# A change to a kernel

A Trainium2 kernel in Tile for eight cores. Each change is traced through the code before it is run; then its result is given, and at the end why.

## The inputs

From the reference program:

~~~python
kernel_name = 'mk_flamingo_gated_d1_seqx_r8_45d129'
~~~

The reference program's inputs, by name, type and shape, before any split over the cores:

~~~text
x: bfloat16 [2, 256, 256]
ctx_512: bfloat16 [2, 512, 64]
g_xattn: bfloat16 [1]
g_ffn: bfloat16 [1]
L0_xattn_Wq: bfloat16 [2048, 256]
L0_xattn_w_kc_q: bfloat16 [16, 128, 192]
L0_xattn_w_kc_kv: bfloat16 [16, 128, 64]
L0_xattn_W_qr: bfloat16 [16, 192, 64]
L0_xattn_W_kr: bfloat16 [16, 64, 64]
L0_xattn_Wo: bfloat16 [256, 2048]
L0_ffn_gate_w: bfloat16 [64, 256]
L0_ffn_gu_w: bfloat16 [64, 128, 256]
L0_ffn_dp_w: bfloat16 [64, 256, 64]
L0_ffn_sh_gate_w: bfloat16 [64, 256]
L0_ffn_sh_up_w: bfloat16 [64, 256]
L0_ffn_sh_down_w: bfloat16 [256, 64]
L0_ffn_sh_gate1_w: bfloat16 [1, 256]
~~~

## The kernel

This version passes the check below.

~~~python
import numpy as np
from concourse import mybir
from concourse.masks import make_identity
AF = mybir.ActivationFunctionType
ALU = mybir.AluOpType
AX = mybir.AxisListType
BF = mybir.dt.bfloat16
F32 = mybir.dt.float32
ALL = ("core_a", "core_b", "hbm")
def input_shard_spec():
    return {
        "x": ("core_a", ("core_b", "hbm"), None),
        "ctx_512": ("core_a", None, None),
        "L0_xattn_Wq": (ALL, None),
        "L0_xattn_w_kc_q": (ALL, None, None),
        "L0_xattn_w_kc_kv": (ALL, None, None),
        "L0_xattn_W_qr": (ALL, None, None),
        "L0_xattn_W_kr": (ALL, None, None),
        "L0_xattn_Wo": (None, ALL),
        "L0_ffn_gu_w": (ALL, None, None),
        "L0_ffn_dp_w": (ALL, None, None),
    }
def rope_table():
    d = np.arange(0, 64, 2, dtype=np.float32)
    inv = 1.0 / 10000.0 ** (d / 64)
    t = np.arange(512, dtype=np.float32)
    fr = t[:, None] * inv[None, :].astype(np.float32)
    sin, cos = np.sin(fr), np.cos(fr)
    sin[:, :16] *= -1.0
    tab = np.stack([cos.reshape(128, 4, 32), sin.reshape(128, 4, 32)], axis=1)
    return np.ascontiguousarray(tab.astype(np.float32)).reshape(128, 256)
ENG = mybir.EngineType
def kernel(tc, ins, outs):
    nc = tc.nc
    tab_d = nc.inline_tensor(rope_table(), name="rope_tab")
    with tc.sbuf_pool(name="sb", bufs=1) as sb, tc.psum_pool(name="ps", bufs=1) as ps:
        with tc.manual_schedule(engines={ENG.PE, ENG.DVE, ENG.Activation, ENG.Pool, ENG.SP}):
            body(tc, nc, ins, outs[0], tab_d, sb, ps)
def body(tc, nc, ins, out, tab_d, sb, ps):
    V, A, G, T = nc.vector, nc.scalar, nc.gpsimd, nc.tensor
    mm = T.matmul
    def S(shape, dt, name):
        return sb.tile(shape, dt, name=name)
    cnt = [0]
    def P(bank, shape=(128, 512), dt=F32):
        cnt[0] += 1
        return ps.tile(list(shape), dt, tag=f"b{bank}", bufs=1, name=f"p{bank}_{cnt[0]}")
    x_own = S([64, 260], BF, "x_own")
    ctx = S([128, 4, 64], BF, "ctx")
    tab = S([128, 2, 4, 32], F32, "tab")
    wq = S([128, 2, 256], BF, "wq")
    wkq = S([128, 2, 192], BF, "wkq")
    wkv = S([128, 2, 64], BF, "wkv")
    wqr = S([96, 2, 2, 64], BF, "wqr")
    wkr = S([64, 2, 64], BF, "wkr")
    wo = S([128, 2, 256], BF, "wo")
    s1 = S([128, 256], BF, "s1")
    s2 = S([65, 256], BF, "s2")
    shd = S([128, 2, 64], BF, "shd")
    guw = S([128, 8, 256], BF, "guw")
    dpw = S([128, 2, 8, 64], BF, "dpw")
    gx = S([128, 2], BF, "gx")
    D1, D2 = nc.sync.dma_start, nc.scalar.dma_start
    A.preload_act_table_set("natural_log_exp_and_others")
    D1(out=x_own[:, 0:256], in_=ins["x"][0])
    D2(out=wqr[:], in_=ins["L0_xattn_W_qr"][:].rearrange("h (c p) r -> p h c r", c=2))
    D1(out=wkr[:], in_=ins["L0_xattn_W_kr"][:].rearrange("h d r -> d h r"))
    D2(out=wkq[:], in_=ins["L0_xattn_w_kc_q"][:].rearrange("h k q -> k h q"))
    D1(out=wq[:], in_=ins["L0_xattn_Wq"][:].rearrange("(h k) d -> k h d", h=2))
    D2(out=ctx[:], in_=ins["ctx_512"][0].rearrange("(p j) d -> p j d", j=4))
    D1(out=tab[:].rearrange("p a j d -> p (a j d)"), in_=tab_d[:])
    D1(out=wo[:], in_=ins["L0_xattn_Wo"][:].rearrange("(c n) k -> n c k", c=2))
    D1(out=gx[:, 0:1], in_=ins["g_xattn"][:].unsqueeze(0).to_broadcast([128, 1]))
    D1(out=gx[:, 1:2], in_=ins["g_ffn"][:].unsqueeze(0).to_broadcast([128, 1]))
    for k in range(2):
        D1(out=guw[:, 4 * k:4 * k + 4], in_=ins["L0_ffn_gu_w"][4 * k:4 * k + 4].rearrange("e i d -> i e d"))
    D1(out=wkv[:], in_=ins["L0_xattn_w_kc_kv"][:].rearrange("h k d -> k h d"))
    D1(out=s1[0:64, :], in_=ins["L0_ffn_gate_w"][:])
    D1(out=s1[64:128, :], in_=ins["L0_ffn_sh_gate_w"][:])
    D1(out=s2[0:64, :], in_=ins["L0_ffn_sh_up_w"][:])
    D1(out=s2[64:65, :], in_=ins["L0_ffn_sh_gate1_w"][:])
    D1(out=shd[:], in_=ins["L0_ffn_sh_down_w"][:].rearrange("(c p) i -> p c i", c=2))
    for c in range(2):
        D1(out=dpw[:, c], in_=ins["L0_ffn_dp_w"][:, 128 * c:128 * c + 128, :].rearrange("e p i -> p e i"))
    ident = S([128, 128], BF, "ident")
    ident2 = S([128, 64], BF, "ident2")
    ones = S([128, 128], BF, "ones")
    sel = S([128, 4, 128], BF, "sel")
    selt = S([128, 3, 128], BF, "selt")
    perm = S([64, 128], BF, "perm")
    i16 = S([128, 16], BF, "i16")
    eps = S([128, 1], F32, "eps")
    wtr = S([128, 8, 64], BF, "wtr")
    q0 = S([128, 8, 64], BF, "q0")
    q1 = S([128, 8, 64], BF, "q1")
    ka0 = S([128, 4, 128], BF, "ka0")
    ka1 = S([128, 4, 128], BF, "ka1")
    kv = S([128, 4, 132], BF, "kv")
    dum = S([128, 512], BF, "dum")
    xnT_all = S([128, 8, 2, 64], BF, "xnT_all")
    o_all = S([128, 8, 260], BF, "o_all")
    xn1T_all = S([128, 8, 2, 64], BF, "xn1T_all")
    rec = S([128, 4, 256], BF, "rec")
    fin_all = [S([48, 8, 256], BF, "fin_all0"), S([16, 8, 256], BF, "fin_all1")]
    V.memset(dum[:], 0.0)
    V.memset(eps[:], 1e-5)
    V.memset(x_own[:, 256:260], 0.0)
    make_identity(nc, ident[:])
    def dummy(n, cols=512, bank=7):
        pd = P(bank)
        for _ in range(n):
            mm(pd[:, 0:cols], dum[:, 0:128], dum[:, 0:cols], start=True, stop=True)
    with tc.collective(
        replica_groups=[list(range(8))],
        shared_outs=[xnT_all[:], o_all[:], xn1T_all[:], rec[:], fin_all[0][:], fin_all[1][:], q0[0:64], q1[64:128], wtr[0:8]],
        sems=10,
    ) as cc:
        sems = cc.sems
        bc = cc.remote_dma_broadcast_einops
        G.memset(ka0[64:128], 1.0)
        G.memset(ka1[0:64], 1.0)
        G.memset(kv[:, :, 128:129], 1.0)
        G.memset(ones[:], 1.0 / 256)
        G.memset(wtr[:], 0.0)
        dummy(7)
        st = S([64, 6], F32, "st")
        ag = S([64, 2], F32, "ag")
        lv = S([64, 2], F32, "lv")
        V.bn_stats(st[:], x_own[:, 0:256])
        V.bn_aggr(ag[:], st[:])
        A.activation(lv[:, 0:1], ag[:, 1:2], AF.Ln, bias=eps[0:64])
        A.activation(lv[:, 1:2], lv[:, 0:1], AF.Exp, scale=-0.5)
        xc = S([64, 256], BF, "xc")
        V.tensor_scalar(xc[:], x_own[:, 0:256], ag[:, 0:1], None, op0=ALU.subtract)
        dg = S([64, 64], BF, "dg")
        V.tensor_scalar(dg[:], ident[0:64, 0:64], lv[:, 1:2], None, op0=ALU.mult)
        wT = S([64, 512], BF, "wT")
        pw = P(2, (64, 512), BF)
        for h in range(2):
            for c in range(2):
                T.transpose(pw[:, 192 * h + 96 * c:192 * h + 96 * c + 96], wqr[:, h, c, :], ident[0:96, 0:96])
        for h in range(2):
            T.transpose(pw[:, 384 + 64 * h:448 + 64 * h], wkr[:, h, :], ident[0:64, 0:64])
        pt = P(6, (128, 2, 64))
        for c in range(2):
            mm(pt[:, c], xc[:, 128 * c:128 * c + 128], dg[:], start=True, stop=True)
        xT = S([128, 2, 64], BF, "xT")
        A.copy(wT[:], pw[:])
        V.tensor_copy(xT[:], pt[:])
        bc(xnT_all[:], xT[:], remote_sem=sems[0], repeat="R p c t -> S p R c t")
        r1 = S([128, 4, 64], F32, "r1")
        r2 = S([128, 4, 64], F32, "r2")
        def pairs(ap):
            return ap.rearrange("p j (a b) -> p j a b", b=2)
        def dup(ap, n):
            return ap.unsqueeze(3).to_broadcast([128, 4, n, 2])
        G.tensor_tensor(pairs(r1[:]), pairs(ctx[:]), dup(tab[:, 0], 32), op=ALU.mult)
        G.tensor_tensor(i16[:], ident[:, 0:16], ident[:, 16:32], op=ALU.add)
        for k in range(2, 8):
            G.tensor_tensor(i16[:], i16[:], ident[:, 16 * k:16 * k + 16], op=ALU.add)
        G.memset(selt[:], 0.0)
        for t in range(3):
            G.tensor_copy(selt[:, t, 16 * t:16 * t + 16], i16[:])
        t1 = S([96, 2, 2, 256], BF, "t1")
        p1 = [P(0, (96, 2, 256)), P(1, (96, 2, 256))]
        for h in range(2):
            for c in range(2):
                mm(p1[h][:, c], wkq[:, h, 96 * c:96 * c + 96], wq[:, h, :], start=True, stop=True)
        p2 = P(3, (96, 2, 2, 64))
        for h in range(2):
            for c in range(2):
                mm(p2[:, h, c], wT[:, 192 * h + 96 * c:192 * h + 96 * c + 96], wT[:, 384 + 64 * h:448 + 64 * h], start=True, stop=True)
        bcw = S([96, 2, 2, 64], BF, "bcw")
        A.copy(t1[:, 0], p1[0][:])
        V.tensor_copy(t1[:, 1], p1[1][:])
        A.copy(bcw[:], p2[:])
        V.tensor_tensor(pairs(r2[:, :, 0:32]), pairs(ctx[:, :, 32:64]), dup(tab[:, 1, :, 0:16], 16), op=ALU.mult)
        V.tensor_tensor(pairs(r2[:, :, 32:64]), pairs(ctx[:, :, 0:32]), dup(tab[:, 1, :, 16:32], 16), op=ALU.mult)
        p3 = [P(4, (128, 2, 64)), P(5, (128, 2, 64))]
        mh = S([128, 2, 128], BF, "mh")
        for c in range(2):
            for h in range(2):
                for k in range(2):
                    mm(p3[c][:, h], t1[:, h, k, 128 * c:128 * c + 128], bcw[:, h, k, :], start=(k == 0), stop=(k == 1))
        A.copy(mh[:, 0].rearrange("p (h k) -> p h k", h=2), p3[0][:])
        V.tensor_copy(mh[:, 1].rearrange("p (h k) -> p h k", h=2), p3[1][:])
        V.tensor_tensor(kv[:, :, 0:64], r1[:], r2[:], op=ALU.add)
        V.tensor_copy(kv[:, :, 64:128], kv[:, :, 0:64])
        cc.wait_inc(sems[0], 16, acquire=[xnT_all[:]])
        pqs = [P(0, (128, 4, 64)), P(1, (128, 4, 64))]
        for k in range(2):
            for c in range(2):
                mm(pqs[k][:], mh[:, c, :], xnT_all[:, 4 * k:4 * k + 4, c, :], start=(c == 0), stop=(c == 1))
        qs = S([128, 8, 64], BF, "qs")
        V.tensor_copy(qs[:, 0:4], pqs[0][:])
        A.copy(qs[:, 4:8], pqs[1][:])
        bc(q0[0:64], qs[0:64], remote_sem=sems[1], rearrange="R p S t -> S p R t")
        bc(q1[64:128], qs[64:128], remote_sem=sems[2], rearrange="R p S t -> S p R t")
        G.tensor_tensor(ident2[:], ident[:, 0:64], ident[:, 64:128], op=ALU.add)
        pkv = P(2, (128, 4, 128), BF)
        for j in range(4):
            T.transpose(pkv[:, j], kv[:, j, 0:128], ident[:])
        V.tensor_copy(ka0[0:64], pkv[0:64])
        A.copy(ka1[64:128], pkv[64:128])
        ga = S([128, 12], F32, "ga")
        tg = S([128, 4], F32, "tg")
        A.activation(ga[:, 0:2], gx[:], AF.Abs)
        A.activation(ga[:, 2:4], ga[:, 0:2], AF.Exp, scale=-2.0)
        A.activation(ga[:, 4:6], gx[:], AF.Sign)
        A.activation(ga[:, 6:8], ga[:, 2:4], AF.Ln, bias=1.0)
        A.activation(ga[:, 8:10], ga[:, 6:8], AF.Exp, scale=-1.0)
        G.tensor_tensor(ga[:, 10:12], ga[:, 2:4], ga[:, 4:6], op=ALU.mult)
        G.tensor_tensor(ga[:, 10:12], ga[:, 4:6], ga[:, 10:12], op=ALU.subtract)
        G.tensor_tensor(tg[:, 0:2], ga[:, 10:12], ga[:, 8:10], op=ALU.mult)
        G.tensor_scalar(tg[:, 2:3], tg[:, 1:2], 0.5, None, op0=ALU.mult)
        po = P(3, (128, 2, 2, 128), BF)
        pm = P(6, (128, 2))
        for h in range(2):
            for c in range(2):
                T.transpose(po[:, h, c], wo[:, c, 128 * h:128 * h + 128], ident[:])
            for c in range(2):
                mm(pm[:, h:h + 1], wo[:, c, 128 * h:128 * h + 128], ones[:, 0:1], start=(c == 0), stop=(c == 1))
        woT = S([128, 2, 260], BF, "woT")
        wom = S([128, 2], F32, "wom")
        V.tensor_copy(wom[:], pm[:])
        V.tensor_copy(woT[:, :, 256:257], wom[:].unsqueeze(2))
        for h in range(2):
            V.tensor_scalar(woT[:, h, 0:256], po[:, h].rearrange("p c n -> p (c n)"), wom[:, h:h + 1], None, op0=ALU.subtract)
        guT = S([128, 4, 2, 2, 128], BF, "guT")
        dT = S([128, 4, 2, 128], BF, "dT")
        ws = S([128, 2, 193], BF, "ws")
        shdT = S([64, 2, 128], BF, "shdT")
        def prep_gu(p, bank, eng):
            pw = P(bank, (128, 2, 2, 128), BF)
            for e in range(2):
                for c in range(2):
                    T.transpose(pw[:, e, c], guw[:, 2 * p + e, 128 * c:128 * c + 128], ident[:])
            if eng is None:
                return pw
            eng(guT[:, p].rearrange("p c g (e i) -> p e (c g) i", e=2), pw[:].rearrange("p e c (g i) -> p e (c g) i", g=2))
        def prep_d(c, bank, eng):
            pw = P(bank, (128, 4, 128), BF)
            for p in range(4):
                T.transpose(pw[:, p], dpw[:, c, 2 * p:2 * p + 2, :].rearrange("p e i -> p (e i)"), ident[:])
            eng(dT[:, :, c, :], pw[:])
        def prep_s(bank):
            pw = P(bank, (128, 1024), BF)
            for c in range(2):
                T.transpose(pw[:, 256 * c:256 * c + 128], s1[:, 128 * c:128 * c + 128], ident[:])
                T.transpose(pw[:, 256 * c + 128:256 * c + 193], s2[:, 128 * c:128 * c + 128], ident[0:65, 0:65])
                T.transpose(pw[0:64, 512 + 128 * c:640 + 128 * c], shd[:, c, :], ident[:])
            return pw
        prep_gu(0, 5, A.copy)
        cc.wait_inc(sems[1], 16, acquire=[q0[0:64]])
        cc.wait_inc(sems[2], 16, acquire=[q1[64:128]])
        nm = S([128, 8], F32, "nm")
        ctxn = S([128, 4, 2, 64], BF, "ctxn")
        ctxT = S([128, 4, 128], BF, "ctxT")
        ex = S([128, 4, 2, 4, 128], BF, "ex")
        def scores(r):
            pa = P(r % 3)
            mm(pa[64:128], q0[0:64, r, :], ka0[0:64].rearrange("p j l -> p (j l)"), start=True, stop=True)
            mm(pa[0:64], q1[64:128, r, :], ka1[64:128].rearrange("p j l -> p (j l)"), start=True, stop=True)
            V.tensor_reduce(nm[:, r:r + 1], pa[:], axis=AX.X, op=ALU.max, negate=True)
        def diag(g):
            rs = slice(2 * g, 2 * g + 2)
            (V if g == 3 else G).tensor_tensor(
                q0[64:128, rs], ident2[64:128].unsqueeze(1).to_broadcast([64, 2, 64]),
                nm[64:128, rs].unsqueeze(2).to_broadcast([64, 2, 64]), op=ALU.mult)
            G.tensor_tensor(q1[0:64, rs], ident2[0:64].unsqueeze(1).to_broadcast([64, 2, 64]),
                            nm[0:64, rs].unsqueeze(2).to_broadcast([64, 2, 64]), op=ALU.mult)
        def expo(g):
            for h, (q, ka) in enumerate(((q0, ka0), (q1, ka1))):
                pb = P(((3, 4), (3, 4), (0, 3), (1, 4))[g][h], (128, 4, 128))
                for j in range(4):
                    mm(pb[:, j], ka[:, j, :], q[:, 2 * g:2 * g + 2, :].rearrange("p r t -> p (r t)"), start=True, stop=True)
                A.activation(ex[:, g, h], pb[:], AF.Exp)
        pcs = {}
        def pv(g):
            pc = P((5, 7, 0, 3)[g], (128, 2, 65))
            pcs[g] = pc
            for h in range(2):
                for j in range(4):
                    mm(pc[:, h], ex[:, g, h, j, :], kv[:, j, 64:129], start=(j == 0), stop=(j == 3))
        def norm(g):
            pc = pcs[g]
            ri = S([128, 2], F32, f"ri{g}")
            V.reciprocal(ri[:], pc[:, :, 64])
            V.tensor_tensor(ctxn[:, g], pc[:, :, 0:64], ri[:].unsqueeze(2).to_broadcast([128, 2, 64]), op=ALU.mult)
        def oproj(gs, bank):
            n = len(gs)
            pct = P(bank, (128, n, 128), BF)
            for i, g in enumerate(gs):
                T.transpose(pct[:, i], ctxn[:, g].rearrange("p h d -> p (h d)"), ident[:])
            V.tensor_copy(ctxT[:, gs[0]:gs[0] + n], pct[:])
        def cols(r):
            return ctxT[:, r // 2, 64 * (r % 2):64 * (r % 2) + 64]
        def oproj2(g):
            for r in (2 * g, 2 * g + 1):
                for c in range(2):
                    mm(pxT[:, c], o_all[:, r, 128 * c:128 * c + 128], cols(r), start=False, stop=(r == 7 and c == 1))
        def resid(g):
            for r in (2 * g, 2 * g + 1):
                mm(px[:], cols(r), o_all[:, r, 0:257], start=False, stop=(r == 7))
        scores(0)
        scores(1)
        po2 = P(4, (128, 257))
        for h in range(2):
            mm(po2[64 * h:64 * h + 64, :], wkv[:, h, :], woT[:, h, 0:257], start=True, stop=True)
        osb = S([128, 260], BF, "osb")
        G.memset(osb[:, 256:260], 0.0)
        A.activation(osb[:, 0:257], po2[:], AF.Copy, scale=tg[:, 0:1])
        bc(o_all[:], osb[:], remote_sem=sems[3], repeat="R p f -> S p R f")
        diag(0)
        scores(2)
        prep_gu(1, 6, A.copy)
        scores(3)
        diag(1)
        scores(4)
        scores(5)
        diag(2)
        expo(0)
        scores(6)
        scores(7)
        diag(3)
        expo(1)
        expo(2)
        pv(0)
        pv(1)
        norm(0)
        norm(1)
        expo(3)
        pxT = P(6, (128, 2, 64))
        for c in range(2):
            mm(pxT[:, c], xc[:, 128 * c:128 * c + 128], ident[0:64, 0:64], start=(c == 0), stop=False)
        pv(2)
        oproj((0, 1), 2)
        norm(2)
        cc.wait_inc(sems[3], 16, acquire=[o_all[:]])
        pv(3)
        norm(3)
        oproj((2,), 1)
        oproj2(0)
        oproj2(1)
        px = P(7, (64, 257))
        mm(px[:], ident[0:64, 0:64], x_own[:, 0:257], start=True, stop=False)
        oproj((3,), 2)
        oproj2(2)
        oproj2(3)
        resid(0)
        resid(1)
        G.memset(perm[:], 0.0)
        G.tensor_copy(perm[:, 0:16], ident[0:64, 48:64])
        G.memset(sel[:], 0.0)
        for p in range(4):
            G.tensor_copy(
                sel[0:8, p, :].rearrange("p (e i) -> p e i", e=2),
                ident[0:8, 2 * p:2 * p + 2].unsqueeze(2).to_broadcast([8, 2, 64]),
            )
        sq = S([128, 2, 64], BF, "sq")
        A.activation(sq[:], pxT[:], AF.Square)
        pvr = P(5, (128, 64))
        for c in range(2):
            mm(pvr[:], ones[:], sq[:, c], start=(c == 0), stop=(c == 1))
        lv2 = S([128, 2, 64], F32, "lv2")
        A.activation(lv2[:, 0], pvr[:], AF.Ln, bias=eps[:])
        A.activation(lv2[:, 1], lv2[:, 0], AF.Exp, scale=-0.5)
        pws = prep_s(1)
        A.copy(ws[:], pws[:, 0:512].rearrange("p (c n) -> p c n", c=2)[:, :, 0:193])
        xn1T = S([128, 2, 64], BF, "xn1T")
        V.tensor_tensor(xn1T[:], pxT[:], lv2[:, 1].unsqueeze(1).to_broadcast([128, 2, 64]), op=ALU.mult)
        bc(xn1T_all[:], xn1T[:], remote_sem=sems[4], repeat="R p c t -> S p R c t")
        prep_gu(2, 3, V.tensor_copy)
        prep_d(0, 0, A.copy)
        pr = P(5, (64, 193))
        for c in range(2):
            mm(pr[:], xn1T[:, c, :], ws[:, c, :], start=(c == 0), stop=(c == 1))
        pw3 = prep_gu(3, 4, None)
        resid(2)
        resid(3)
        t8 = S([64, 8], F32, "t8")
        V.max(t8[:], pr[:, 0:64])
        nmx = S([64, 1], F32, "nmx")
        V.tensor_scalar(nmx[:], t8[:, 0:1], -1.0, None, op0=ALU.mult)
        xm = S([64, 1], F32, "xm")
        V.tensor_copy(xm[:], px[:, 256:257])
        V.tensor_copy(shdT[:].rearrange("p c n -> p (c n)"), pws[0:64, 512:768])
        V.tensor_copy(guT[:, 3].rearrange("p c g (e i) -> p e (c g) i", e=2), pw3[:].rearrange("p e c (g i) -> p e (c g) i", g=2))
        le = S([64, 64], F32, "le")
        A.activation(le[:], pr[:, 0:64], AF.Exp, bias=nmx[:])
        A.preload_act_table_set("silu_and_others")
        wu = S([64, 64], F32, "wu")
        wsum = S([64, 2], F32, "wsum")
        V.scalar_tensor_tensor(wu[:], pr[:, 0:64], t8[:, 7:8], le[:], op0=ALU.is_ge, op1=ALU.mult, accum_out=wsum[:, 0:1])
        V.reciprocal(wsum[:, 1:2], wsum[:, 0:1])
        wn = S([64, 64], BF, "wn")
        V.tensor_scalar(wn[:], wu[:], wsum[:, 1:2], tg[0:64, 1:2], op0=ALU.mult, op1=ALU.mult)
        prep_d(1, 3, V.tensor_copy)
        dummy(1, 512, 0)
        cc.wait_inc(sems[4], 16, acquire=[xn1T_all[:]])
        xv = xn1T_all[:].rearrange("p r c (t i) -> p c t r i", t=4)
        wv = wtr[:].rearrange("p r (t i) -> p t r i", t=4)
        its, iws, sgs, pds, pus, wbs = {}, {}, {}, {}, {}, {}
        part = S([128, 4, 256], BF, "part")
        TS = (slice(0, 3), slice(3, 4))
        NT = (3, 1)
        def flat(ap):
            return ap.rearrange("p t r i -> p (t r i)")
        def gate(f, p):
            pg = P(p % 2, (128, NT[f], 8, 16))
            for c in range(2):
                mm(pg[:], guT[:, p, c, 0, :], xv[:, c, TS[f]], start=(c == 0), stop=(c == 1))
            sgs[f, p] = S([128, 128 * NT[f]], BF, f"sg{f}{p}")
            A.activation(sgs[f, p][:], flat(pg[:]), AF.Silu)
        def up(f, p, mul=True):
            pu = P(2 + p % 2, (128, NT[f], 8, 16))
            for c in range(2):
                mm(pu[:], guT[:, p, c, 1, :], xv[:, c, TS[f]], start=(c == 0), stop=(c == 1))
            pus[f, p] = pu
            if mul:
                upm(f, p)
        def upm(f, p):
            its[f, p] = S([128, 128 * NT[f]], BF, f"it{f}{p}")
            V.tensor_tensor(its[f, p][:], flat(pus[f, p][:]), sgs[f, p][:], op=ALU.mult)
        def wgt(f, p):
            pwb = P(4 + p % 2, (128, NT[f], 8, 16))
            mm(pwb[:], sel[:, p, :], wv[:, TS[f]], start=True, stop=True)
            wbs[f, p] = S([128, 128 * NT[f]], BF, f"wb{f}{p}")
            A.copy(wbs[f, p][:], flat(pwb[:]))
        def iw(f, p):
            iws[f, p] = S([128, 128 * NT[f]], BF, f"iw{f}{p}")
            V.tensor_tensor(iws[f, p][:], its[f, p][:], wbs[f, p][:], op=ALU.mult)
        def down(f, p):
            d = dT[:, p].rearrange("p c n -> p (c n)")
            if f == 0:
                if p == 0:
                    pds[0] = [P(6, (128, 2, 256)), P(7, (128, 256))]
                for t in range(3):
                    o = pds[0][0][:, t] if t < 2 else pds[0][1][:]
                    mm(o, iws[0, p][:, 128 * t:128 * t + 128], d, start=(p == 0 and t != 1), stop=(p == 3 and t != 0))
            else:
                if p == 0:
                    pds[1] = [P(0, (128, 128)), P(5, (128, 128))]
                for k in range(2):
                    mm(pds[1][k][:], iws[1, p], d[:, 128 * k:128 * k + 128], start=(p == 0), stop=(p == 3))
        def send(f):
            if f == 0:
                A.copy(part[:, 0:2], pds[0][0][:])
                V.tensor_copy(part[:, 2], pds[0][1][:])
            else:
                V.tensor_copy(part[:, 3, 0:128], pds[1][0][:])
                A.copy(part[:, 3, 128:256], pds[1][1][:])
            bc(rec[:, TS[f]], part[:, TS[f]], remote_sem=sems[6 + f],
               rearrange="R (S i) t f -> S (R i) t f", sizes={"S": 8})
        pfs = {}
        def base(f):
            if f == 0:
                pfs[0] = [P(1, (128, 256))]
            else:
                pfs[1] = [P(3, (128, 256))]
            n = 256 // len(pfs[f])
            for k, pf in enumerate(pfs[f]):
                cs = slice(n * k, n * k + n)
                mm(pf[:], ident[0:64, :] if f == 0 else perm[:], x1[:, cs], start=True, stop=False)
                mm(pf[:], shiT[:, 48 * f:48 * f + 128], shdT[:].rearrange("p c n -> p (c n)")[:, cs], start=False, stop=False)
        def combine(f):
            cc.wait_inc(sems[6 + f], 16, acquire=[rec[:, TS[f]]])
            n = 256 // len(pfs[f])
            rows = 16 * NT[f]
            fin = S([rows, 256], BF, f"fin{f}")
            for k, pf in enumerate(pfs[f]):
                cs = slice(n * k, n * k + n)
                for t in range(NT[f]):
                    mm(pf[:], selt[:, t, :], rec[:, 3 * f + t, cs], start=False, stop=(t == NT[f] - 1))
            for k, pf in enumerate(pfs[f]):
                cs = slice(n * k, n * k + n)
                A.copy(fin[:, cs], pf[0:rows])
            bc(fin_all[f][:], fin[:], remote_sem=sems[8 + f], repeat="R p f -> S p R f")
        def gate1():
            pg = P(0, (128, 4, 128))
            for p in range(4):
                for c in range(2):
                    mm(pg[:, p].rearrange("p (r i) -> p r i", i=16), guT[:, p, c, 0, :], xn1T_all[:, :, c, 48:64], start=(c == 0), stop=(c == 1))
            sgs[1] = S([128, 4, 128], BF, "sg1")
            A.activation(sgs[1][:], pg[:], AF.Silu)
        def wgt1():
            pwb = P(4, (128, 4, 128))
            for p in range(4):
                mm(pwb[:, p].rearrange("p (r i) -> p r i", i=16), sel[:, p, :], wtr[:, :, 48:64], start=True, stop=True)
            wbs[1] = S([128, 4, 128], BF, "wb1")
            A.copy(wbs[1][:], pwb[:])
        def up1():
            pu = P(2, (128, 4, 128))
            for p in range(4):
                for c in range(2):
                    mm(pu[:, p].rearrange("p (r i) -> p r i", i=16), guT[:, p, c, 1, :], xn1T_all[:, :, c, 48:64], start=(c == 0), stop=(c == 1))
            it = S([128, 4, 128], BF, "it1")
            w = S([128, 4, 128], BF, "iw1")
            for k in range(2):
                V.tensor_tensor(it[:, 2 * k:2 * k + 2], pu[:, 2 * k:2 * k + 2], sgs[1][:, 2 * k:2 * k + 2], op=ALU.mult)
            for k in range(2):
                V.tensor_tensor(w[:, 2 * k:2 * k + 2], it[:, 2 * k:2 * k + 2], wbs[1][:, 2 * k:2 * k + 2], op=ALU.mult)
            for p in range(4):
                iws[1, p] = w[:, p]
        gate(0, 0)
        pwt = P(4, (64, 64), BF)
        T.transpose(pwt[:], wn[:], ident[0:64, 0:64])
        up(0, 0, False)
        wts = S([64, 64], BF, "wts")
        V.tensor_copy(wts[:], pwt[:])
        bc(wtr[0:8], wts[:], remote_sem=sems[5], rearrange="R (S e) t -> S e R t", sizes={"S": 8})
        upm(0, 0)
        x1 = S([64, 256], BF, "x1")
        A.activation(x1[:], px[:, 0:256], AF.Identity, bias=xm[:])
        gate(0, 1)
        up(0, 1)
        shs = S([64, 64], BF, "shs")
        sm = S([64, 2], F32, "sm")
        A.activation(shs[:], pr[:, 64:128], AF.Silu)
        A.activation(sm[:, 0:1], pr[:, 192:193], AF.Tanh, scale=0.5)
        A.activation(sm[:, 1:2], sm[:, 0:1], AF.Identity, bias=tg[0:64, 2:3], scale=tg[0:64, 2:3])
        gate(0, 2)
        up(0, 2)
        cc.wait_inc(sems[5], 16, acquire=[wtr[0:8]])
        wgt(0, 0)
        iw(0, 0)
        shi = S([64, 64], BF, "shi")
        V.scalar_tensor_tensor(shi[:], pr[:, 128:192], sm[:, 1:2], shs[:], op0=ALU.mult, op1=ALU.mult)
        gate(0, 3)
        up(0, 3)
        wgt(0, 1)
        iw(0, 1)
        wgt(0, 2)
        iw(0, 2)
        down(0, 0)
        wgt(0, 3)
        iw(0, 3)
        psi = P(3, (64, 64), BF)
        T.transpose(psi[:], shi[:], ident[0:64, 0:64])
        shiT = S([64, 176], BF, "shiT")
        G.memset(shiT[:, 64:176], 0.0)
        V.tensor_copy(shiT[:, 0:64], psi[:])
        gate1()
        down(0, 1)
        down(0, 2)
        down(0, 3)
        send(0)
        wgt1()
        up1()
        base(0)
        base(1)
        for p in range(4):
            down(1, p)
        send(1)
        combine(0)
        combine(1)
        for f in range(2):
            cc.wait_inc(sems[8 + f], 16, acquire=[fin_all[f][:]])
    ov = out[:, :, :].rearrange("b (r t) d -> t (b r) d", t=64)
    nc.scalar.dma_start(out=ov[0:48], in_=fin_all[0][:])
    nc.sync.dma_start(out=ov[48:64], in_=fin_all[1][:])
~~~

## The check

Each version is built for the chip and then run in the instruction-level simulator with its race detector on. The run must end, and the outputs must be finite and agree with the reference within bounds. A version can fail by a data race, a semaphore race, a deadlock, NaN or inf, wrong values, a read of memory that it has not written, or a refusal by the build. The simulator fills memory that was never written with NaN and refuses most reads of bytes that still belong to an earlier tile. Tile gives a tile its slot at its first write; tiles of one tag take their slots in the order in which the code first writes them, while other ready work may be reordered; a deadlock over slots is found when the kernel is built.

## Change 1, to the kernel above

~~~diff
--- before.py
+++ after.py
@@ -242,13 +242,19 @@
             pw = P(bank, (128, 4, 128), BF)
             for p in range(4):
                 T.transpose(pw[:, p], dpw[:, c, 2 * p:2 * p + 2, :].rearrange("p e i -> p (e i)"), ident[:])
+            if eng is None:
+                return pw
             eng(dT[:, :, c, :], pw[:])
         def prep_s(bank):
-            pw = P(bank, (128, 1024), BF)
+            pw = P(bank, (128, 512), BF)
             for c in range(2):
                 T.transpose(pw[:, 256 * c:256 * c + 128], s1[:, 128 * c:128 * c + 128], ident[:])
                 T.transpose(pw[:, 256 * c + 128:256 * c + 193], s2[:, 128 * c:128 * c + 128], ident[0:65, 0:65])
-                T.transpose(pw[0:64, 512 + 128 * c:640 + 128 * c], shd[:, c, :], ident[:])
+            V.tensor_copy(ws[:], pw[:].rearrange("p (c n) -> p c n", c=2)[:, :, 0:193])
+        def prep_sd(bank):
+            pw = P(bank, (64, 256), BF)
+            for c in range(2):
+                T.transpose(pw[:, 128 * c:128 * c + 128], shd[:, c, :], ident[:])
             return pw
         prep_gu(0, 5, A.copy)
         cc.wait_inc(sems[1], 16, acquire=[q0[0:64]])
@@ -347,8 +353,6 @@
         oproj((3,), 2)
         oproj2(2)
         oproj2(3)
-        resid(0)
-        resid(1)
         G.memset(perm[:], 0.0)
         G.tensor_copy(perm[:, 0:16], ident[0:64, 48:64])
         G.memset(sel[:], 0.0)
@@ -359,32 +363,31 @@
             )
         sq = S([128, 2, 64], BF, "sq")
         A.activation(sq[:], pxT[:], AF.Square)
+        prep_s(1)
         pvr = P(5, (128, 64))
         for c in range(2):
             mm(pvr[:], ones[:], sq[:, c], start=(c == 0), stop=(c == 1))
         lv2 = S([128, 2, 64], F32, "lv2")
         A.activation(lv2[:, 0], pvr[:], AF.Ln, bias=eps[:])
         A.activation(lv2[:, 1], lv2[:, 0], AF.Exp, scale=-0.5)
-        pws = prep_s(1)
-        A.copy(ws[:], pws[:, 0:512].rearrange("p (c n) -> p c n", c=2)[:, :, 0:193])
         xn1T = S([128, 2, 64], BF, "xn1T")
         V.tensor_tensor(xn1T[:], pxT[:], lv2[:, 1].unsqueeze(1).to_broadcast([128, 2, 64]), op=ALU.mult)
         bc(xn1T_all[:], xn1T[:], remote_sem=sems[4], repeat="R p c t -> S p R c t")
         prep_gu(2, 3, V.tensor_copy)
         prep_d(0, 0, A.copy)
+        pws = prep_sd(1)
+        resid(0)
         pr = P(5, (64, 193))
         for c in range(2):
             mm(pr[:], xn1T[:, c, :], ws[:, c, :], start=(c == 0), stop=(c == 1))
         pw3 = prep_gu(3, 4, None)
+        resid(1)
         resid(2)
         resid(3)
         t8 = S([64, 8], F32, "t8")
         V.max(t8[:], pr[:, 0:64])
         nmx = S([64, 1], F32, "nmx")
         V.tensor_scalar(nmx[:], t8[:, 0:1], -1.0, None, op0=ALU.mult)
-        xm = S([64, 1], F32, "xm")
-        V.tensor_copy(xm[:], px[:, 256:257])
-        V.tensor_copy(shdT[:].rearrange("p c n -> p (c n)"), pws[0:64, 512:768])
         V.tensor_copy(guT[:, 3].rearrange("p c g (e i) -> p e (c g) i", e=2), pw3[:].rearrange("p e c (g i) -> p e (c g) i", g=2))
         le = S([64, 64], F32, "le")
         A.activation(le[:], pr[:, 0:64], AF.Exp, bias=nmx[:])
@@ -395,8 +398,8 @@
         V.reciprocal(wsum[:, 1:2], wsum[:, 0:1])
         wn = S([64, 64], BF, "wn")
         V.tensor_scalar(wn[:], wu[:], wsum[:, 1:2], tg[0:64, 1:2], op0=ALU.mult, op1=ALU.mult)
-        prep_d(1, 3, V.tensor_copy)
-        dummy(1, 512, 0)
+        pwd = prep_d(1, 3, None)
+        xm = S([64, 1], F32, "xm")
         cc.wait_inc(sems[4], 16, acquire=[xn1T_all[:]])
         xv = xn1T_all[:].rearrange("p r c (t i) -> p c t r i", t=4)
         wv = wtr[:].rearrange("p r (t i) -> p t r i", t=4)
@@ -509,44 +512,48 @@
         wts = S([64, 64], BF, "wts")
         V.tensor_copy(wts[:], pwt[:])
         bc(wtr[0:8], wts[:], remote_sem=sems[5], rearrange="R (S e) t -> S e R t", sizes={"S": 8})
-        upm(0, 0)
-        x1 = S([64, 256], BF, "x1")
-        A.activation(x1[:], px[:, 0:256], AF.Identity, bias=xm[:])
-        gate(0, 1)
-        up(0, 1)
+        V.tensor_copy(dT[:, :, 1, :], pwd[:])
+        V.tensor_copy(xm[:], px[:, 256:257])
         shs = S([64, 64], BF, "shs")
         sm = S([64, 2], F32, "sm")
+        A.activation(sm[:, 0:1], pr[:, 192:193], AF.Tanh, scale=0.5)
         A.activation(shs[:], pr[:, 64:128], AF.Silu)
-        A.activation(sm[:, 0:1], pr[:, 192:193], AF.Tanh, scale=0.5)
-        A.activation(sm[:, 1:2], sm[:, 0:1], AF.Identity, bias=tg[0:64, 2:3], scale=tg[0:64, 2:3])
-        gate(0, 2)
-        up(0, 2)
+        G.tensor_scalar(sm[:, 1:2], sm[:, 0:1], 1.0, tg[0:64, 2:3], op0=ALU.add, op1=ALU.mult)
+        upm(0, 0)
+        gate(0, 1)
+        up(0, 1, False)
+        shi = S([64, 64], BF, "shi")
+        V.scalar_tensor_tensor(shi[:], pr[:, 128:192], sm[:, 1:2], shs[:], op0=ALU.mult, op1=ALU.mult)
+        upm(0, 1)
+        x1 = S([64, 256], BF, "x1")
         cc.wait_inc(sems[5], 16, acquire=[wtr[0:8]])
         wgt(0, 0)
         iw(0, 0)
-        shi = S([64, 64], BF, "shi")
-        V.scalar_tensor_tensor(shi[:], pr[:, 128:192], sm[:, 1:2], shs[:], op0=ALU.mult, op1=ALU.mult)
-        gate(0, 3)
-        up(0, 3)
+        gate(0, 2)
+        up(0, 2)
         wgt(0, 1)
         iw(0, 1)
-        wgt(0, 2)
-        iw(0, 2)
-        down(0, 0)
-        wgt(0, 3)
-        iw(0, 3)
         psi = P(3, (64, 64), BF)
         T.transpose(psi[:], shi[:], ident[0:64, 0:64])
         shiT = S([64, 176], BF, "shiT")
         G.memset(shiT[:, 64:176], 0.0)
         V.tensor_copy(shiT[:, 0:64], psi[:])
+        A.activation(x1[:], px[:, 0:256], AF.Identity, bias=xm[:])
+        V.tensor_copy(shdT[:].rearrange("p c n -> p (c n)"), pws[:])
+        gate(0, 3)
+        down(0, 0)
+        up(0, 3)
+        wgt(0, 2)
+        iw(0, 2)
+        down(0, 1)
+        wgt(0, 3)
+        iw(0, 3)
         gate1()
-        down(0, 1)
         down(0, 2)
+        wgt1()
+        up1()
         down(0, 3)
         send(0)
-        wgt1()
-        up1()
         base(0)
         base(1)
         for p in range(4):
~~~

### Trace

1. The hunks, in order.
 - `prep_d` gains `if eng is None: return pw`.
 - `prep_s` shrinks to `(128, 512)` BF and copies `ws` itself on V. The `shd` transposes move to the new `prep_sd`, a `(64, 256)` BF tile that is returned unread.
 - `resid(0)` and `resid(1)` leave their old place.
 - `prep_s(1)` moves up before `pvr`, and the `A.copy` of `ws` goes.
 - `pws = prep_sd(1)` is added after `prep_d(0, 0, A.copy)`. `resid(0)` goes before `pr`, and `resid(1)` after `pw3`.
 - The `xm` copy and the `shdT` copy leave this place.
 - `prep_d(1, 3, None)` returns `pwd`, and `dummy(1, 512, 0)` goes.
 - In the FFN part, the `dT[:, :, 1, :]`, `xm`, `sm`, `shi`, `x1` and `shdT` work and the order of `gate`/`up`/`wgt`/`iw`/`down` change. No semaphore number changes.

2. Early `prep_s(1)`. Bank 1 (tag `b1`) last held the tile of `oproj((2,), 1)`, read by `V.tensor_copy(ctxT...)`, which stands earlier in the code. The new tile is 512 BF, or 1024 bytes, inside a 2048-byte bank. The columns written are 256c to 256c+192, and the read `[:, :, 0:193]` covers exactly those. `s2` has 65 rows, so its transpose gives 65 columns: 128+65 = 193. Nothing unwritten is read. `ws` is written before the `pr` matmuls read it.

3. `sq` and `pvr`. Does V's `ws` copy hold up the `lv2` chain? It waits only for PE transposes that precede it. V's `xn1T` waits for A's `lv2`, and A waits for PE's `pvr`, which follows the transposes. There is no cycle here.

4. `prep_sd(1)` takes `b1` again. The `ws` copy was the only reader of the earlier tile and comes earlier, so this allocation proceeds. The tile holds 64 partitions × 512 bytes, and `shd[:, c, :]` is [128, 64], transposed to [64, 128]. Shapes agree. From here `b1` belongs to `pws` until its only reader has run: `V.tensor_copy(shdT[:].rearrange("p c n -> p (c n)"), pws[:])`.

5. The residual group in bank 7. `px` starts with `start=True` from `x_own`; `resid(0)` to `resid(3)` add with `start=False`, and the stop falls at r == 7. The other matmuls between them write banks 5 and 4. The Trainium skill says a start clears written bits only in its own bank and quadrants, so the sum in bank 7 survives. `xm` and `x1` read `px` after all four, and both precede `down(0, 0)`, the next user of `b7`. This suspicion closes on the line order.

6. `pwd` in bank 3. `prep_gu(2, 3, V.tensor_copy)` is drained first, so `pwd` gets `b3`. The next `b3` tile is in `up(0, 1, False)`: `P(2 + p % 2)` with p = 1. The reader `V.tensor_copy(dT[:, :, 1, :], pwd[:])` stands before `gate(0, 1)` in the code. On V, what comes before it is the `wn` chain, the `guT[:, 3]` copy from `pw3` and the `wts` copy, and none of them needs bank 3. This one is released in time.

7. The same question for `pws`: which tile of tag `b1` is first written next? `gate(f, p)` opens `pg = P(p % 2, ...)`. With p = 0, `gate(0, 0)` takes bank 0, whose `prep_d(0, 0, A.copy)` tile has been copied. With p = 1, `gate(0, 1)` takes bank 1, with `bufs=1`. So its first matmul needs `pws` released, which needs the `shdT` copy on V.

8. Where is that copy on V? After `bc(wtr[0:8], ...)` the V order as written is:
 - the `dT` copy, then the `xm` copy;
 - `upm(0, 0)`;
 - `shi`;
 - `upm(0, 1)`;
 - `iw(0, 0)`, `upm` of `up(0, 2)`, `iw(0, 1)`;
 - the `shiT` copy from `psi`;
 - the `shdT` copy.
 
 `upm(0, 1)` reads `pus[0, 1]`, written by PE in `up(0, 1, False)`, and `sgs[0, 1]`, made by A from the `pg` of `gate(0, 1)`.

9. The PE order is `gate(0, 0)`, the `pwt` transpose, `up(0, 0, False)`, `gate(0, 1)`, `up(0, 1, False)`. PE stands at `gate(0, 1)` waiting for `b1`. V stands at `upm(0, 1)` waiting for PE matmuls and an A result that both come after that point. The copy that frees `b1` is behind `upm(0, 1)` on V. That is a closed cycle.

10. Could the scheduler lift the `shdT` copy, whose inputs are ready? The body runs under `tc.manual_schedule(engines={ENG.PE, ENG.DVE, ENG.Activation, ENG.Pool, ENG.SP})`, which names PE and V. On the printed lines, that fixes their order to the code's. In the version before, the reader of `pws` stood with the `xm` copy, ahead of every `gate`, so the cycle did not exist. Only free reordering on V would break it.

11. The remaining places.
 - `G.tensor_scalar(sm[:, 1:2], sm[:, 0:1], 1.0, tg[0:64, 2:3], add, mult)` reads SBUF only and gives (tanh+1)·tg2, equal to the former bias-plus-scale form.
 - `shi` reads `pr` before `wgt(0, 1)` reuses bank 5.
 - `psi` takes `b3` after `upm(0, 1)` and is copied before `up(0, 3)`.
 - `gate1` takes bank 0 after the `gate(0, 2)` read.
 - `wgt1` takes bank 4 after the `wgt(0, 2)` copy.
 - `up1` takes bank 2 after `upm(0, 2)`.
 - `shdT` and `x1` are written before `base` reads them.
 
 None of these adds a fault.

12. Weighing. The one fault found is the slot cycle on `b1`: `gate(0, 1)` needs the slot of `pws`, whose sole reader follows `upm(0, 1)` on V. It holds on every schedule that keeps the written order, and it comes before any value could be compared. The forecast is a deadlock, most likely found when the kernel is built. The doubt left is whether ready V work may be moved ahead under the manual schedule.

Verdict before the run: it deadlocks (chance of passing: 6 in 100).

### Result

The version deadlocked.

~~~text
concourse.bass_interp.DeadlockException: Deadlock detected!
Tile p1_53_598 (needed by I-599, InstMatmult from kernel.py::415) is waiting for a slot of tag 'b1' of pool 'ps' (bufs=1); all of that tag's slots are held by p1_46_535.
If the tiles on a line above must be live at the same time, raise bufs= for their tag or give some of them another tag.
Core 0, ins I-600, InstMatmult from kernel.py::415 deadlocked waiting for instruction I-599, InstMatmult from kernel.py::415 to start in instruction I-600
Core 0, ins I-602, InstActivation from kernel.py::417 deadlocked waiting for instruction I-600, InstMatmult from kernel.py::415 to complete in instruction I-602
Core 0, ins I-604, InstMatmult from kernel.py::421 deadlocked waiting for instruction I-600, InstMatmult from kernel.py::415 to start in instruction I-604
Core 0, ins I-605, InstMatmult from kernel.py::421 deadlocked waiting for instruction I-604, InstMatmult from kernel.py::421 to start in instruction I-605
Core 0, ins I-609, InstTensorTensor from kernel.py::427 deadlocked waiting for instruction I-602, InstActivation from kernel.py::417 to complete in instruction I-609
Core 0, ins I-609, InstTensorTensor from kernel.py::427 deadlocked waiting for instruction I-605, InstMatmult from kernel.py::421 to complete in instruction I-609
Core 0, ins I-613, InstMatmult from kernel.py::430 deadlocked waiting for instruction I-605, InstMatmult from kernel.py::421 to start in instruction I-613
Core 0, ins I-615, InstTensorCopy from kernel.py::432 deadlocked waiting for instruction I-613, InstMatmult from kernel.py::430 to complete in instruction I-615
Core 0, ins I-615, InstTensorCopy from kernel.py::432 deadlocked waiting for instruction I-602, InstActivation from kernel.py::417 to start in instruction I-615
Core 0, ins I-617, InstTensorTensor from kernel.py::435 deadlocked waiting for instruction I-615, InstTensorCopy from 
~~~

## Trying a fix

Steps 7 to 9 found this fault. I-599 is the first matmul of `gate(0, 1)`, its tile p1_53_598; the holder p1_46_535 is `pws`. I-609 is `upm(0, 1)`, which stands before the `shdT` copy. That copy must precede `gate(0, 1)`; the message is cut after I-617.

~~~diff
--- before.py
+++ after.py
@@ -515,4 +515,5 @@
         V.tensor_copy(dT[:, :, 1, :], pwd[:])
         V.tensor_copy(xm[:], px[:, 256:257])
+        V.tensor_copy(shdT[:].rearrange("p c n -> p (c n)"), pws[:])
         shs = S([64, 64], BF, "shs")
         sm = S([64, 2], F32, "sm")
@@ -540,5 +541,4 @@
         V.tensor_copy(shiT[:, 0:64], psi[:])
         A.activation(x1[:], px[:, 0:256], AF.Identity, bias=xm[:])
-        V.tensor_copy(shdT[:].rearrange("p c n -> p (c n)"), pws[:])
         gate(0, 3)
         down(0, 0)
~~~

The moved copy needs only the transposes of `prep_sd(1)`, so bank 1 is free before `gate(0, 1)`. Recounting the later tiles, banks 0 and 2 to 7 each have their last reader ahead of the next user, and `shdT` is still written before `base`. No tile is added. The remaining risk is a second fault behind the deadlock, such as a refusal of the new Pool `tensor_scalar` or a race; neither shows in the printed lines. Chance of passing: 90 in 100.

The patched version passed the check.

The run confirms that with the `shdT` copy ahead of `upm(0, 0)` the check passes, though it was not run on a chip. The patch cures the fault and gives up only the late place of that copy. "That copy must precede `gate(0, 1)`" is too strict: on the printed lines it is enough that the copy stands ahead of `upm(0, 1)` on V.

## Why change 1 failed

The deciding rule is in the code: `P` gives each bank tag one slot with `bufs=1`, and `manual_schedule` keeps the written order on PE and V. The slot's last reader may therefore have nothing ahead of it on its engine that needs the next tile of that tag. Before the change the copy stood beside the `xm` copy, ahead of every `gate`.

On a chip. The build stops while the instructions are being ordered, so no program exists and nothing reaches a chip.

The trace in hindsight. The forecast was right. Step 8 decided it by listing the V order up to the `shdT` copy, and step 9 closed the cycle; both hold.

Step 10 was an inference from the `manual_schedule` line. The result settles its doubt: the ready copy on V was not lifted over `upm(0, 1)`. The trace named no second fault, and the patched version passes with the other moves that steps 5, 6 and 11 closed.

To carry over. When a change moves the last reader of a tile whose tag has one slot, or the first write of the next tile of that tag, under a manual schedule, check that nothing that must run before the reader, ahead of it on its engine or among its inputs, depends on that next tile.
